# A change to a kernel

A Trainium2 kernel in Tile for eight cores. Each change is traced through the code before it is run; then its result is given, and at the end why.

## The inputs

From the reference program:

~~~python
kernel_name = 'mk_decoder_postln_d1_seqx_r8_6158b8'
~~~

The reference program's inputs, by name, type and shape, before any split over the cores:

~~~text
x: bfloat16 [32, 64, 128]
ctx_1024: bfloat16 [32, 64, 128]
L0_attn_in_proj_w: bfloat16 [384, 128]
L0_attn_in_proj_b: bfloat16 [384]
L0_attn_out_proj_w: bfloat16 [128, 128]
L0_attn_out_proj_b: bfloat16 [128]
L0_xattn_Wq: bfloat16 [128, 128]
L0_xattn_bq: bfloat16 [128]
L0_xattn_Wk: bfloat16 [128, 128]
L0_xattn_bk: bfloat16 [128]
L0_xattn_Wv: bfloat16 [128, 128]
L0_xattn_bv: bfloat16 [128]
L0_xattn_Wo: bfloat16 [128, 128]
L0_xattn_bo: bfloat16 [128]
L0_ffn_sW1: bfloat16 [1, 128, 512]
L0_ffn_sb1: bfloat16 [1, 512]
L0_ffn_sW2: bfloat16 [1, 512, 128]
L0_ffn_sb2: bfloat16 [1, 128]
L0_ffn_rW1: bfloat16 [15, 128, 256]
L0_ffn_rb1: bfloat16 [15, 256]
L0_ffn_rW2: bfloat16 [15, 256, 128]
L0_ffn_rb2: bfloat16 [15, 128]
L0_ffn_gW: bfloat16 [128, 15]
L0_ffn_gb: bfloat16 [15]
~~~

## The kernel

This version passes the check below. Lines that stand in the diff are not repeated here, as marked.

~~~python
from concourse import mybir
import numpy as np
import ml_dtypes
AF = mybir.ActivationFunctionType
ALU = mybir.AluOpType
AX = mybir.AxisListType
BF = mybir.dt.bfloat16
F32 = mybir.dt.float32
EPS = 1e-5
def input_shard_spec():
    ax = ("core_a", "core_b", "hbm")
    return {"x": (None, ax, None), "ctx_1024": (ax, None, None)}
# ... lines 13 to 411 stand in the diff
~~~

## The check

Each version is built for the chip and then run in the instruction-level simulator with its race detector on. The run must end, and the outputs must be finite and agree with the reference within bounds. A version can fail by a data race, a semaphore race, a deadlock, NaN or inf, wrong values, a read of memory that it has not written, or a refusal by the build. The simulator fills memory that was never written with NaN and refuses most reads of bytes that still belong to an earlier tile. Tile gives a tile its slot at its first write; tiles of one tag take their slots in the order in which the code first writes them, while other ready work may be reordered; a deadlock over slots is found when the kernel is built. The race detector takes semaphore waits and drains, with what follows from them, as order. Queue order serves between TensorE's matmuls and transposes, except in the row-tile case below; on another engine it does not order a compute instruction's write after an earlier compute instruction's read, whatever the distance. It also counts as data races, when nothing orders them, two engines on one PSUM bank and 32-partition quadrant, reads included; two matmuls from different row tiles of one tiling mode into one bank and quadrant; and two Pool instructions in which different Q7 cores both read or both write the same 16 partitions, the cores being counted from each operand's start partition. A wait on an engine's compute instruction covers its earlier compute instructions. Most reads of SBUF or PSUM bytes last written under another tensor's name are refused, padding included.

## Change 1, to the kernel above

~~~diff
--- before.py
+++ after.py
@@ -13,399 +13,449 @@
 def _consts():
     p = np.arange(128)
     ident = np.eye(128)
-    negi = -np.eye(128)
     maskq = ((p[:, None] % 32) // 8 == np.arange(4)[None, :]).astype(np.float64)
-    selq = (p[:, None] % 32 == np.arange(32)[None, :]).astype(np.float64)
-    mask2 = (p[:, None] // 32 == np.arange(4)[None, :]).astype(np.float64)
     sel = np.zeros((128, 8, 32))
     for g in range(4):
         for b in range(8):
             sel[32 * g + b, b, :] = -1.0
-    parts = [ident, negi, maskq, selq, mask2, sel.reshape(128, 256), 2.0 * ident]
+    res = np.eye(128)
+    res[0:127, 127] = -1.0
+    res[127, :] = 0.0
+    parts = [ident, maskq, -ident, sel.reshape(128, 256), res, 2.0 * res]
     return np.concatenate(parts, axis=1).astype(ml_dtypes.bfloat16)
 def kernel(tc, ins, outs):
+    with tc.manual_schedule():
+        _body(tc, ins, outs)
+def _body(tc, ins, outs):
     nc = tc.nc
     out = outs[0]
-    MM = nc.tensor.matmul
+    V, A, G, SP = nc.vector, nc.scalar, nc.gpsimd, nc.sync
     def mm(o, l, r, start=True, stop=True, tp=None):
-        return MM(o, lhsT=l, rhs=r, start=start, stop=stop, skip_group_check=True, tile_position=tp)
-    cnp = _consts()
-    cd = nc.inline_tensor(cnp, name="kconsts")
+        return nc.tensor.matmul(o, lhsT=l, rhs=r, start=start, stop=stop, skip_group_check=True, tile_position=tp)
+    T = nc.tensor.transpose
+    cd = nc.inline_tensor(_consts(), name="kconsts")
     with tc.sbuf_pool(name="sb", bufs=1) as pool, tc.psum_pool(name="ps", bufs=1) as pp:
         def sb(name, shape, dt=BF):
             return pool.tile(shape, dt, name=name)
         def ps(name, shape, bank, dt=F32):
             return pp.tile(shape, dt, name=name, offset=2048 * bank)
-        nc.scalar.preload_act_table_set("natural_log_exp_and_others")
         xs = sb("xs", [128, 2, 128])
         xv = ins["x"].rearrange("s (t b) e -> t b s e", t=2)
-        for t in range(2):
-            nc.sync.dma_start(out=xs[:, t, :], in_=xv[t])
-        ct = sb("ct", [128, cnp.shape[1]])
-        nc.scalar.dma_start(out=ct[:], in_=cd[:, :])
+        ct = sb("ct", [128, 516])
         ws = sb("ws", [128, 3, 128])
-        nc.sync.dma_start(out=ws[:], in_=ins["L0_attn_in_proj_w"].rearrange("(k p) i -> p k i", p=128))
         inb = sb("inb", [1, 384])
-        nc.scalar.dma_start(out=inb[:], in_=ins["L0_attn_in_proj_b"][:].unsqueeze(0))
         cs = sb("cs", [128, 2, 128])
-        nc.sync.dma_start(out=cs[:], in_=ins["ctx_1024"].rearrange("n t e -> (n t) e").rearrange("(t p) e -> p t e", p=128))
         wos = sb("wos", [128, 128])
-        nc.sync.dma_start(out=wos[:], in_=ins["L0_attn_out_proj_w"][:, :])
+        wx = sb("wx", [128, 2, 128])
+        NW = 512 + 3840
+        W = sb("W", [128, NW + 144])
+        Wb = sb("Wb", [128, NW + 144])
+        bxt = sb("bxt", [16, 2, 4, 32])
+        wop = sb("wop", [128, 4, 128])
+        res = sb("res", [128, 2, 128])
         ob = sb("ob", [1, 128])
-        nc.gpsimd.dma_start(out=ob[:], in_=ins["L0_attn_out_proj_b"][:].unsqueeze(0))
-        wx = sb("wx", [128, 3, 128])
-        for i, k in enumerate(("q", "k", "v")):
-            nc.sync.dma_start(out=wx[:, i, :], in_=ins["L0_xattn_W" + k][:, :])
-        bxt = sb("bxt", [16, 3, 4, 32])
-        nc.vector.memset(bxt[:], 0.0)
-        for i, k in enumerate(("q", "k", "v")):
+        rb2 = sb("rb2", [15, 128])
+        w2s = sb("w2s", [128, 4, 128])
+        w2r = sb("w2r", [128, 15, 2, 128])
+        A.dma_start(out=ct[:], in_=cd[:, 0:516])
+        for t in range(2):
+            SP.dma_start(out=xs[:, t, :], in_=xv[t])
+        A.dma_start(out=inb[:], in_=ins["L0_attn_in_proj_b"][:].unsqueeze(0))
+        A.preload_act_table_set("natural_log_exp_and_others")
+        SP.dma_start(out=ws[:], in_=ins["L0_attn_in_proj_w"].rearrange("(k p) i -> p k i", p=128))
+        SP.dma_start(out=wos[:], in_=ins["L0_attn_out_proj_w"][:, :])
+        SP.dma_start(out=cs[:], in_=ins["ctx_1024"].rearrange("n t e -> (n t) e").rearrange("(t p) e -> p t e", p=128))
+        for i, k in enumerate(("k", "v")):
+            SP.dma_start(out=wx[:, i, :], in_=ins["L0_xattn_W" + k][:, :])
+        SP.dma_start(out=W[0:127, NW + 16:NW + 144], in_=ins["L0_xattn_Wq"][0:127, :])
+        SP.dma_start(out=Wb[0:127, NW + 16:NW + 144], in_=ins["L0_xattn_Wq"][127:128, :].to_broadcast([127, 128]))
+        SP.dma_start(out=W[0:127, 0:512], in_=ins["L0_ffn_sW1"][0, 0:127, :])
+        SP.dma_start(out=Wb[0:127, 0:512], in_=ins["L0_ffn_sW1"][0, 127:128, :].to_broadcast([127, 512]))
+        for e0, e1 in ((0, 7), (7, 15)):
+            c = slice(512 + 256 * e0, 512 + 256 * e1)
+            n = e1 - e0
+            SP.dma_start(out=W[0:127, c].rearrange("d (e f) -> d e f", e=n),
+                         in_=ins["L0_ffn_rW1"][e0:e1, 0:127, :].rearrange("e d f -> d e f"))
+            SP.dma_start(out=Wb[0:127, c].rearrange("d (e f) -> d e f", e=n),
+                         in_=ins["L0_ffn_rW1"][e0:e1, 127:128, :].rearrange("e d f -> d e f").to_broadcast([127, n, 256]))
+        SP.dma_start(out=w2s[:], in_=ins["L0_ffn_sW2"][0].rearrange("(p k) d -> p k d", k=4))
+        SP.dma_start(out=w2r[:], in_=ins["L0_ffn_rW2"].rearrange("e (p j) d -> p e j d", j=2))
+        ones = sb("ones", [1, 256])
+        V.memset(ones[:], 1.0)
+        epst = sb("epst", [128, 1], F32)
+        V.memset(epst[:], EPS)
+        mhalf = sb("mhalf", [128, 1], F32)
+        V.memset(mhalf[:], -0.5)
+        nm = sb("nm", [128, 4, 32])
+        V.memset(nm[:], 0.0)
+        vX = sb("vX", [128, 2, 4, 4, 9])
+        V.memset(vX[:, :, :, :, 8:9], 1.0)
+        x1n = sb("x1n", [128, 2, 128])
+        V.memset(x1n[:, :, 127:128], 1.0)
+        x2n = [sb(f"x2n{p}", [128, 128]) for p in range(2)]
+        for p in range(2):
+            V.memset(x2n[p][:, 127:128], 1.0)
+        V.memset(bxt[:], 0.0)
+        wqp = sb("wqp", [128, 16, 32])
+        G.memset(wqp[:], 0.0)
+        G.memset(wop[:], 0.0)
+        G.dma_start(out=ob[:], in_=ins["L0_attn_out_proj_b"][:].unsqueeze(0))
+        G.dma_start(out=W[127:128, NW + 16:NW + 144], in_=ins["L0_xattn_bq"][:].unsqueeze(0))
+        G.dma_start(out=Wb[127:128, NW + 16:NW + 144], in_=cd[127:128, 516:644])
+        for i, k in enumerate(("k", "v")):
             src = ins["L0_xattn_b" + k].rearrange("(c d) -> c d", d=8)
-            nc.gpsimd.dma_start(out=bxt[:, i, :, 0:8], in_=src.unsqueeze(1).to_broadcast([16, 4, 8]))
-        wop = sb("wop", [128, 4, 128])
-        nc.gpsimd.memset(wop[:], 0.0)
+            G.dma_start(out=bxt[:, i, :, 0:8], in_=src.unsqueeze(1).to_broadcast([16, 4, 8]))
+        G.dma_start(out=res[0:127], in_=cd[0:127, 516:772].rearrange("p (a c) -> p a c", a=2))
+        G.dma_start(out=res[127:128, 0, :], in_=ins["L0_xattn_bo"][:].unsqueeze(0))
+        G.dma_start(out=res[127:128, 1, :], in_=ins["L0_ffn_sb2"][:, :])
         wo4 = ins["L0_xattn_Wo"].rearrange("(g c d) e -> g d c e", g=4, c=4)
         for g in range(4):
-            nc.gpsimd.dma_start(out=wop[32 * g:32 * g + 8, :, :], in_=wo4[g])
-        xbo = sb("xbo", [1, 128])
-        nc.gpsimd.dma_start(out=xbo[:], in_=ins["L0_xattn_bo"][:].unsqueeze(0))
-        gw = sb("gw", [128, 15])
-        nc.gpsimd.dma_start(out=gw[:], in_=ins["L0_ffn_gW"][:, :])
-        gb = sb("gb", [1, 15])
-        nc.gpsimd.dma_start(out=gb[:], in_=ins["L0_ffn_gb"][:].unsqueeze(0))
-        sb1 = sb("sb1", [1, 512])
-        nc.gpsimd.dma_start(out=sb1[:], in_=ins["L0_ffn_sb1"][:, :])
-        rb1 = sb("rb1", [1, 15 * 256])
-        nc.gpsimd.dma_start(out=rb1[:], in_=ins["L0_ffn_rb1"].rearrange("e f -> (e f)").unsqueeze(0))
-        sb2 = sb("sb2", [1, 128])
-        nc.gpsimd.dma_start(out=sb2[:], in_=ins["L0_ffn_sb2"][:, :])
-        rb2 = sb("rb2", [15, 128])
-        nc.gpsimd.dma_start(out=rb2[:], in_=ins["L0_ffn_rb2"][:, :])
-        w1s = sb("w1s", [128, 512])
-        nc.sync.dma_start(out=w1s[:], in_=ins["L0_ffn_sW1"][0])
-        w1r = sb("w1r", [128, 15, 256])
-        w2s = sb("w2s", [128, 4, 128])
-        w2r = sb("w2r", [128, 15, 2, 128])
-        nc.sync.dma_start(out=w1r[:], in_=ins["L0_ffn_rW1"].rearrange("e d f -> d e f"))
-        nc.sync.dma_start(out=w2s[:], in_=ins["L0_ffn_sW2"][0].rearrange("(p k) d -> p k d", k=4))
-        nc.sync.dma_start(out=w2r[:], in_=ins["L0_ffn_rW2"].rearrange("e (p j) d -> p e j d", j=2))
+            G.dma_start(out=wop[32 * g:32 * g + 8, :, :], in_=wo4[g])
+        G.dma_start(out=W[0:127, NW:NW + 15], in_=ins["L0_ffn_gW"][0:127, :])
+        G.dma_start(out=Wb[0:127, NW:NW + 15], in_=ins["L0_ffn_gW"][127:128, :].to_broadcast([127, 15]))
+        G.dma_start(out=W[127:128, NW:NW + 15], in_=ins["L0_ffn_gb"][:].unsqueeze(0))
+        G.dma_start(out=W[127:128, 0:512], in_=ins["L0_ffn_sb1"][:, :])
+        G.dma_start(out=W[127:128, 512:NW], in_=ins["L0_ffn_rb1"].rearrange("e f -> (e f)").unsqueeze(0))
+        G.dma_start(out=rb2[:], in_=ins["L0_ffn_rb2"][:, :])
+        def fold(a, b):
+            V.tensor_tensor(W[0:127, a:b], W[0:127, a:b], Wb[0:127, a:b], ALU.subtract)
         ident = ct[:, 0:128]
-        negi = ct[:, 128:256]
-        maskq = ct[:, 256:260]
-        selq = ct[:, 260:292]
-        mask2 = ct[:, 292:296]
-        sel = ct[:, 296:552]
-        ident2 = ct[:, 552:680]
-        ones = sb("ones", [1, 512])
-        nc.vector.memset(ones[:], 1.0)
+        maskq = ct[:, 128:132]
+        negi = ct[:, 132:260]
+        sel = ct[:, 260:516]
         maskf = sb("maskf", [128, 4], F32)
-        nc.vector.tensor_copy(maskf[:], maskq)
-        epst = sb("epst", [128, 1], F32)
-        nc.vector.memset(epst[:], EPS)
-        mhalf = sb("mhalf", [128, 1], F32)
-        nc.vector.memset(mhalf[:], -0.5)
-        pxT = ps("pxT", [128, 256], 4, BF)
-        for t in range(2):
-            nc.tensor.transpose(pxT[:, 128 * t:128 * t + 128], xs[:, t, :], ident)
+        V.tensor_copy(maskf[:], maskq)
         xT = sb("xT", [128, 256])
-        nc.vector.tensor_copy(xT[:], pxT[:])
-        pwT = ps("pwT", [128, 3, 128], 5, BF)
-        for k in range(3):
-            nc.tensor.transpose(pwT[:, k, :], ws[:, k, :], ident)
+        for t in range(2):
+            pxT = ps(f"pxT{t}", [128, 128], 4 if t == 0 else 2, BF)
+            T(pxT[:], xs[:, t, :], ident)
+            V.tensor_copy(xT[:, 128 * t:128 * t + 128], pxT[:])
+        pwT = ps("pwT", [128, 2, 128], 5, BF)
+        pwV = ps("pwV", [128, 128], 3, BF)
+        for k in range(2):
+            T(pwT[:, k, :], ws[:, k, :], ident)
+        T(pwV[:], ws[:, 2, :], ident)
         wT = sb("wT", [128, 3, 128])
-        nc.scalar.copy(wT[:], pwT[:])
+        A.copy(wT[:, 0:2], pwT[:])
+        V.tensor_copy(wT[:, 2], pwV[:])
         pQ = ps("pQ", [128, 256], 6)
-        mm(pQ[:], wT[:, 0, :], xT[:], stop=False)
-        mm(pQ[:], inb[:, 0:128], ones[:, 0:256], start=False)
         pK = ps("pK", [128, 256], 7)
-        mm(pK[:], wT[:, 1, :], xT[:], stop=False)
-        mm(pK[:], inb[:, 128:256], ones[:, 0:256], start=False)
         pV = ps("pV", [128, 2, 128], 4)
+        mm(pQ[:], inb[:, 0:128], ones[:, 0:256], stop=False)
+        mm(pK[:], inb[:, 128:256], ones[:, 0:256], stop=False)
+        mm(pQ[:], wT[:, 0, :], xT[:], start=False)
+        mm(pK[:], wT[:, 1, :], xT[:], start=False)
         for bh in range(2):
-            mm(pV[:, bh, :], xT[:, 128 * bh:128 * bh + 128], wT[:, 2, :], start=(bh == 0), stop=False)
-            mm(pV[:, bh, :], ones[:, 0:128], inb[:, 256:384], start=False)
+            mm(pV[:, bh, :], ones[:, 0:128], inb[:, 256:384], start=(bh == 0), stop=False)
+        for bh in range(2):
+            mm(pV[:, bh, :], xT[:, 128 * bh:128 * bh + 128], wT[:, 2, :], start=False)
         kT = sb("kT", [128, 8, 32])
-        nc.scalar.copy(kT[:].rearrange("p b s -> p (b s)"), pK[:])
         qbd = sb("qbd", [128, 8, 4, 32])
-        nc.vector.tensor_tensor(
-            qbd[:, :, 0:2].rearrange("p b h s -> p h b s"),
-            pQ[:].rearrange("p (b s) -> p b s", b=8).unsqueeze(1).to_broadcast([128, 2, 8, 32]),
-            maskq[:, 0:2].unsqueeze(2).unsqueeze(3).to_broadcast([128, 2, 8, 32]), ALU.mult)
+        pQv = pQ[:].rearrange("p (b s) -> p b s", b=8)
+        V.tensor_tensor(qbd[:, :, 0:2].rearrange("p b h s -> p h b s"), pQv.unsqueeze(1).to_broadcast([128, 2, 8, 32]),
+                        maskq[:, 0:2].unsqueeze(2).unsqueeze(3).to_broadcast([128, 2, 8, 32]), ALU.mult)
         for h in (2, 3):
-            nc.scalar.activation(qbd[:, :, h], pQ[:].rearrange("p (b s) -> p b s", b=8), AF.Copy, scale=maskf[:, h:h + 1])
-        vX = sb("vX", [128, 2, 4, 33])
-        nc.gpsimd.memset(vX[:, :, :, 32:33], 1.0)
-        nc.vector.tensor_copy(vX[:, :, :, 0:32], pV[:].rearrange("p a (h c) -> p a h c", h=4))
-        S1 = ps("S1", [128, 4, 512], 0)
+            A.activation(qbd[:, :, h], pQv, AF.Copy, scale=maskf[:, h:h + 1])
+        A.copy(kT[:].rearrange("p b s -> p (b s)"), pK[:])
+        wop_perm = sb("wosp", [128, 4, 4, 8])
+        G.tensor_copy(wop_perm[:], wos[:].rearrange("o (hq h d) -> o h hq d", hq=4, h=4))
+        pcT = ps("pcT", [128, 256], 3, BF)
+        for t in range(2):
+            T(pcT[:, 128 * t:128 * t + 128], cs[:, t, :], ident)
+        cT = sb("cT", [128, 256])
+        V.tensor_copy(cT[:], pcT[:])
+        V.tensor_copy(vX[:, :, :, :, 0:8], pV[:].rearrange("p a (q h d) -> p a q h d", q=4, h=4))
+        S1a = ps("S1a", [128, 4, 512], 0)
         for hq in range(4):
             r = slice(32 * hq, 32 * hq + 32)
             for b in range(8):
-                mm(S1[:, hq, 32 * b:32 * b + 32], qbd[r, b].rearrange("p h s -> p (h s)"), kT[r, b, :], tp=(32 * hq, 0))
-        nm = sb("nm", [128, 4, 32])
-        nc.gpsimd.memset(nm[:], 0.0)
+                mm(S1a[:, hq, 32 * b:32 * b + 32], qbd[r, b].rearrange("p h s -> p (h s)"), kT[r, b, :], tp=(32 * hq, 0))
+        poW = ps("poW", [128, 128], 5, BF)
+        T(poW[:], wop_perm[:].rearrange("o h q d -> o (h q d)"), ident)
+        owT = sb("owT", [128, 128])
+        A.copy(owT[:], poW[:])
+        S1b = ps("S1b", [128, 4, 512], 4)
+        for hq in range(4):
+            r = slice(32 * hq, 32 * hq + 32)
+            for bh in range(2):
+                for b4 in range(4):
+                    b = 4 * bh + b4
+                    mm(S1b[32 * b4:32 * b4 + 32, hq, 128 * bh:128 * bh + 128], kT[r, b, :],
+                       qbd[r, b].rearrange("p h s -> p (h s)"), start=(bh == 0), stop=False, tp=(32 * hq, 32 * b4))
         for a in range(2):
-            nc.vector.tensor_reduce(
-                nm[:, 2 * a:2 * a + 2, 0:8],
-                S1[:, 2 * a:2 * a + 2, 0:256].rearrange("p q (b k) -> p q b k", k=32), AX.X, ALU.max)
-        pnT = ps("pnT", [128, 128], 5, BF)
-        nc.tensor.transpose(pnT[:], nm[:].rearrange("p q b -> p (q b)"), ident)
+            V.tensor_reduce(nm[:, 2 * a:2 * a + 2, 0:8],
+                            S1a[:, 2 * a:2 * a + 2, 0:256].rearrange("p q (b k) -> p q b k", k=32), AX.X, ALU.max)
+        pnT = ps("pnT", [128, 128], 0, BF)
+        T(pnT[:], nm[:].rearrange("p q b -> p (q b)"), ident)
         nmT = sb("nmT", [128, 128])
-        nc.vector.tensor_copy(nmT[:], pnT[:])
+        V.tensor_copy(nmT[:], pnT[:])
         pT = sb("pT", [128, 4, 256])
         for hq in range(4):
             r = slice(32 * hq, 32 * hq + 32)
             for bh in range(2):
                 for b4 in range(4):
                     b = 4 * bh + b4
-                    mm(S1[32 * b4:32 * b4 + 32, hq, 256 + 128 * bh:384 + 128 * bh], kT[r, b, :],
-                       qbd[r, b].rearrange("p h s -> p (h s)"), start=(bh == 0), stop=False, tp=(32 * hq, 32 * b4))
-            for bh in range(2):
-                for b4 in range(4):
-                    b = 4 * bh + b4
-                    mm(S1[32 * b4:32 * b4 + 32, hq, 256 + 128 * bh:384 + 128 * bh], sel[r, 32 * b:32 * b + 32],
+                    mm(S1b[32 * b4:32 * b4 + 32, hq, 128 * bh:128 * bh + 128], sel[r, 32 * b:32 * b + 32],
                        nmT[r, :], start=False, tp=(32 * hq, 32 * b4))
         for a in range(2):
-            nc.scalar.activation(pT[:, 2 * a:2 * a + 2, :], S1[:, 2 * a:2 * a + 2, 256:512], AF.Exp, scale=8.0 ** -0.5)
-        A1 = ps("A1", [128, 4, 512], 4)
-        for b4 in range(4):
-            r = slice(32 * b4, 32 * b4 + 32)
+            A.activation(pT[:, 2 * a:2 * a + 2, :], S1b[:, 2 * a:2 * a + 2, 0:256], AF.Exp, scale=8.0 ** -0.5)
+        V.tensor_tensor(wqp[:, :, 0:8], W[:, NW + 16:NW + 144].rearrange("e (c d) -> e c d", d=8),
+                        Wb[:, NW + 16:NW + 144].rearrange("e (c d) -> e c d", d=8), ALU.subtract)
+        fold(0, 2304)
+        A1 = ps("A1", [128, 4, 512], 0)
+        for hq in range(4):
             for bh in range(2):
-                for hq in range(4):
-                    o = (bh * 4 + hq) * 33
-                    mm(A1[:, b4, o:o + 33], pT[r, hq, 128 * bh:128 * bh + 128], vX[r, bh, hq, :], tp=(32 * b4, 0))
-        Av = A1[:, :, 0:264].rearrange("p b (g c) -> p b g c", c=33)
+                o = (bh * 4 + hq) * 9
+                for h in range(4):
+                    for b4 in range(4):
+                        r = slice(32 * b4, 32 * b4 + 32)
+                        mm(A1[32 * h:32 * h + 32, b4, o:o + 9], pT[r, hq, 128 * bh + 32 * h:128 * bh + 32 * h + 32],
+                           vX[r, bh, hq, h, :], tp=(32 * b4, 32 * h))
+        pY = [ps(f"pY{t}", [128, 128], 4 + t) for t in range(2)]
+        for t in range(2):
+            mm(pY[t][:], xT[:, 128 * t:128 * t + 128], ident, stop=False)
+            mm(pY[t][:], ones[:, 0:128], ob[:], start=False, stop=False)
+        Av = A1[:, :, 0:72].rearrange("p b (t q c) -> p b t q c", t=2, q=4)
         rc = sb("rc", [128, 4, 8], F32)
-        nc.vector.reciprocal(rc[:], Av[:, :, :, 32])
-        rm = sb("rm", [128, 32, 4], F32)
-        nc.vector.tensor_tensor(rm[:], rc[:].rearrange("p b g -> p (b g)").unsqueeze(2).to_broadcast([128, 32, 4]),
-                                mask2.unsqueeze(1).to_broadcast([128, 32, 4]), ALU.mult)
-        om = sb("om", [128, 4, 8, 4, 8])
-        pO = ps("pO", [128, 8, 32], 0)
-        for b4 in range(4):
-            nc.vector.tensor_tensor(om[:, b4], Av[:, b4, :, 0:32].rearrange("p g (h d) -> p g h d", h=4),
-                                    rm[:, 8 * b4:8 * b4 + 8, :].unsqueeze(3).to_broadcast([128, 8, 4, 8]), ALU.mult)
-            for bh in range(2):
-                mm(pO[:, 4 * bh + b4, :], om[:, b4, 4 * bh:4 * bh + 4].rearrange("p g h d -> p (g h d)"), selq,
-                   start=(b4 == 0 and bh == 0))
-        oT = sb("oT", [128, 256])
-        nc.scalar.copy(oT[:], pO[:].rearrange("p b s -> p (b s)"))
-        poW = ps("poW", [128, 128], 3, BF)
-        nc.tensor.transpose(poW[:], wos[:], ident)
-        owT = sb("owT", [128, 128])
-        nc.scalar.copy(owT[:], poW[:])
-        def layernorm(y, T, dst, st_name, on_act=False):
-            st = sb(st_name + "s", [128, T, 6], F32)
-            mv = sb(st_name + "m", [128, T, 2], F32)
-            for t in range(T):
-                nc.vector.bn_stats(st[:, t, :], y[t])
-                nc.vector.bn_aggr(mv[:, t, :], st[:, t, :])
-            rs = sb(st_name + "r", [128, T], F32)
-            if on_act:
-                nc.scalar.activation(rs[:], mv[:, :, 1], AF.Ln, bias=epst[:])
-                nc.scalar.activation(rs[:], rs[:], AF.Exp, scale=-0.5)
-            else:
-                ve = sb(st_name + "v", [128, T], F32)
-                nc.vector.tensor_scalar(ve[:], mv[:, :, 1], EPS, None, ALU.add)
-                nc.gpsimd.tensor_tensor(rs[:], ve[:], mhalf[:].to_broadcast([128, T]), ALU.pow)
-            for t in range(T):
-                nc.vector.tensor_scalar(dst[t], y[t], mv[:, t, 0:1], rs[:, t:t + 1], ALU.subtract, ALU.mult)
-        pY = ps("pY", [128, 2, 128], 1)
-        for t in range(2):
-            mm(pY[:, t, :], xT[:, 128 * t:128 * t + 128], ident, start=(t == 0), stop=False)
-            mm(pY[:, t, :], ones[:, 0:128], ob[:], start=False, stop=False)
-        for t in range(2):
-            mm(pY[:, t, :], oT[:, 128 * t:128 * t + 128], owT[:], start=False)
-        x1n = sb("x1n", [128, 2, 128])
-        layernorm([pY[:, 0, :], pY[:, 1, :]], 2, [x1n[:, 0, :], x1n[:, 1, :]], "l1", on_act=True)
-        px1 = ps("px1", [128, 256], 2, BF)
-        for t in range(2):
-            nc.tensor.transpose(px1[:, 128 * t:128 * t + 128], x1n[:, t, :], ident)
+        V.reciprocal(rc[:], Av[:, :, :, :, 8].rearrange("p b t q -> p b (t q)"))
+        om = sb("om", [128, 2, 4, 4, 8])
+        oT = sb("oT", [128, 2, 128])
+        for t in range(2):
+            V.tensor_tensor(om[:, t], Av[:, :, t, :, 0:8],
+                            rc[:, :, 4 * t:4 * t + 4].unsqueeze(3).to_broadcast([128, 4, 4, 8]), ALU.mult)
+            V.transpose(oT[:, t, :], om[:, t].rearrange("p b q d -> p (b q d)"))
+            mm(pY[t][:], oT[:, t, :], owT[:], start=False)
+        def heads8(pt, wsrc, src, bias=None, m=8):
+            if bias is not None:
+                for k in range(2):
+                    mm(pt[:, 8 * k:8 * k + 8, :], bias, ct[0:16, 8 * k:8 * k + 8].unsqueeze(2).to_broadcast([16, 8, 64]), stop=False)
+            for c in range(16):
+                for j in range(4):
+                    mm(pt[32 * j:32 * j + m, c, :], wsrc[:, m * c:m * c + m], src(j),
+                       start=(bias is None and c % 8 == 0), tp=(0, 32 * j))
+        cTv = cT[:].rearrange("e (n hh j r) -> e n hh j r", n=4, hh=4, j=4)
+        csrc = lambda j: cTv[:, :, :, j, :].rearrange("e n hh r -> e (n hh) r")
+        pKx = ps("pKx", [128, 16, 64], 0)
+        heads8(pKx, wx[:, 0], csrc, bxt[:, 0].rearrange("c j d -> c (j d)"))
+        st = sb("l1s", [128, 2, 6], F32)
+        mv = sb("l1m", [128, 2, 2], F32)
+        rs = sb("l1r", [128, 2], F32)
+        for t in range(2):
+            V.bn_stats(st[:, t, :], pY[t][:])
+            V.bn_aggr(mv[:, t, :], st[:, t, :])
+            A.activation(rs[:, t:t + 1], mv[:, t, 1:2], AF.Ln, bias=epst[:])
+            A.activation(rs[:, t:t + 1], rs[:, t:t + 1], AF.Exp, scale=-0.5)
         x1s = sb("x1s", [128, 256])
-        nc.vector.tensor_copy(x1s[:].rearrange("p (s b) -> p s b", b=8), px1[:].rearrange("p (b s) -> p s b", b=8))
+        x1sv = x1s[:].rearrange("e (s b) -> e b s", b=8)
+        px1 = [ps(f"px1{t}", [128, 128], 6 + t, BF) for t in range(2)]
+        for t in range(2):
+            V.tensor_scalar(x1n[:, t, 0:127], pY[t][:, 0:127], mv[:, t, 0:1], rs[:, t:t + 1], ALU.subtract, ALU.mult)
+            T(px1[t][:], x1n[:, t, :], ident)
+            cp = A.copy if t == 0 else V.tensor_copy
+            cp(x1sv[:, 4 * t:4 * t + 4, :], px1[t][:].rearrange("e (b s) -> e b s", b=4))
         x1r = sb("x1r", [128, 8, 32])
         with tc.collective(replica_groups=[list(range(8))], shared_outs=[x1r[:]], sems=1) as cc:
             cc.remote_dma_broadcast_einops(x1r[:], x1s[:], remote_sem=cc.sems[0], rearrange="R p (S c) -> S p R c")
             cc.wait_inc(cc.sems[0], 16, acquire=[x1r[:]])
-        pcT = ps("pcT", [128, 256], 3, BF)
-        for t in range(2):
-            nc.tensor.transpose(pcT[:, 128 * t:128 * t + 128], cs[:, t, :], ident)
-        cT = sb("cT", [128, 256])
-        nc.vector.tensor_copy(cT[:], pcT[:])
-        def heads8(i, pt, src):
-            for k in range(2):
-                mm(pt[:, 8 * k:8 * k + 8, :], bxt[:, i].rearrange("c j d -> c (j d)"),
-                   ct[0:16, 8 * k:8 * k + 8].unsqueeze(2).to_broadcast([16, 8, 64]), stop=False)
-            for c in range(16):
-                for j in range(4):
-                    mm(pt[32 * j:32 * j + 8, c, :], wx[:, i, 8 * c:8 * c + 8], src(j), start=False, tp=(0, 32 * j))
-        def evac2(dst, src):
-            d = dst[:].rearrange("p g c r -> p c g r")
-            s = src[:].rearrange("p c (g r) -> p c g r", r=4)
-            nc.scalar.copy(d[:, 0:8], s[:, 0:8])
-            nc.vector.tensor_copy(d[:, 8:16], s[:, 8:16])
-        cTv = cT[:].rearrange("e (n hh j r) -> e n hh j r", n=4, hh=4, j=4)
-        pKx = ps("pKx", [128, 16, 64], 4)
-        heads8(1, pKx, lambda j: cTv[:, :, :, j, :].rearrange("e n hh r -> e (n hh) r"))
+        pVx = ps("pVx", [128, 16, 64], 2)
+        heads8(pVx, wx[:, 1], csrc, bxt[:, 1].rearrange("c j d -> c (j d)"))
+        def pm(t):
+            return t.rearrange("p c (g r) -> p c g r", r=4)
         kx = sb("kx", [128, 16, 16, 4])
-        evac2(kx, pKx)
-        pVx = ps("pVx", [128, 16, 64], 6)
-        heads8(2, pVx, lambda j: cTv[:, :, :, j, :].rearrange("e n hh r -> e (n hh) r"))
         v8 = sb("v8", [128, 16, 16, 4])
-        evac2(v8, pVx)
-        pVT = ps("pVT", [128, 2, 4, 128], 4, BF)
+        qx = sb("qx", [128, 16, 16, 4])
+        A.copy(kx[:].rearrange("p g c r -> p c g r"), pm(pKx[:]))
+        A.copy(v8[:].rearrange("p g c r -> p c g r"), pm(pVx[:]))
+        fold(2304, NW + 15)
+        x1tok = sb("x1tok", [128, 4, 8, 8])
+        G.tensor_copy(x1tok[:], x1r[:].rearrange("e R (n b) -> e n R b", n=4))
+        x1v = x1r[:].rearrange("e (hh jl) (n jh r) -> e hh jl n jh r", jl=2, n=4, jh=2)
+        pQx = ps("pQx", [128, 16, 64], 4)
+        heads8(pQx, wqp[:].rearrange("e c d -> e (c d)"),
+               lambda j: x1v[:, :, j // 2, :, j % 2, :].rearrange("e hh n r -> e n hh r"), m=32)
+        pVT = ps("pVT", [128, 2, 4, 128], 7, BF)
         for n in range(4):
             p, n2 = n // 2, n % 2
             for hh in range(4):
-                nc.tensor.transpose(pVT[64 * n2:64 * n2 + 64, p, hh, :], v8[:, 4 * n + hh].rearrange("p c r -> p (c r)"), ident)
+                T(pVT[64 * n2:64 * n2 + 64, p, hh, :], v8[:, 4 * n + hh].rearrange("p c r -> p (c r)"), ident)
+        qd = qx[:].rearrange("p g c r -> p c g r")
+        A.copy(qd[:, :, 0:8], pm(pQx[:])[:, :, 0:8])
+        V.tensor_copy(qd[:, :, 8:16], pm(pQx[:])[:, :, 8:16])
         vx = sb("vx", [128, 2, 4, 4, 32])
-        nc.vector.tensor_copy(vx[:].rearrange("p a h j d -> p a h (j d)"), pVT[:])
-        x1v = x1r[:].rearrange("e (hh jl) (n jh r) -> e hh jl n jh r", jl=2, n=4, jh=2)
-        pQx = ps("pQx", [128, 16, 64], 4)
-        heads8(0, pQx, lambda j: x1v[:, :, j // 2, :, j % 2, :].rearrange("e hh n r -> e n hh r"))
-        qx = sb("qx", [128, 16, 16, 4])
-        evac2(qx, pQx)
-        S2 = ps("S2", [128, 4, 2, 4, 64], 0)
+        A.copy(vx[:].rearrange("p a h j d -> p a h (j d)"), pVT[:])
         kxv = kx[:].rearrange("p (n hh) c r -> p n hh (c r)", n=4)
         qxv = qx[:].rearrange("p (n hh) c r -> p n hh (c r)", n=4)
+        S2 = [ps(f"S2{p}", [128, 4, 512], 4 * p) for p in range(2)]
+        S2v = [S2[p][:, :, 0:256].rearrange("p j (h t) -> p j h t", h=4) for p in range(2)]
+        E = [sb(f"E{p}", [128, 4, 4, 64]) for p in range(2)]
+        En = [sb(f"En{p}", [128, 4, 4, 64]) for p in range(2)]
+        mx = sb("mx", [128, 2, 64])
+        lnd = sb("lnd", [128, 2, 64], F32)
+        rcx = sb("rcx", [128, 2, 64])
         for p in range(2):
             for n2 in range(2):
                 n = 2 * p + n2
                 for hh in range(4):
                     for j in range(4):
                         r = slice(32 * j, 32 * j + 8)
-                        mm(S2[64 * n2:64 * n2 + 64, j, p, hh, :], kxv[r, n, hh], qxv[r, n, hh],
-                           start=(p == 0 and hh == 0), stop=False, tp=(32 * j, 64 * n2))
-        mx = sb("mx", [128, 2, 64])
-        E = sb("E", [128, 4, 2, 4, 64])
-        En = sb("En", [128, 4, 2, 4, 64])
-        lnd = sb("lnd", [128, 2, 64], F32)
-        rcx = sb("rcx", [128, 2, 64])
-        for p in range(2):
-            nc.vector.tensor_reduce(mx[:, p, :], S2[:, :, p].rearrange("p j h t -> p t j h"), AX.XY, ALU.max)
+                        mm(S2v[p][64 * n2:64 * n2 + 64, j, hh, :], kxv[r, n, hh], qxv[r, n, hh],
+                           start=(hh == 0), stop=False, tp=(32 * j, 64 * n2))
+        for p in range(2):
+            V.tensor_reduce(mx[:, p, :], S2v[p].rearrange("p j h t -> p t j h"), AX.XY, ALU.max)
             for j in range(4):
-                mm(S2[:, j, p], negi, mx[:, p, :].unsqueeze(1).to_broadcast([128, 4, 64]), start=False)
-            nc.scalar.activation(E[:, :, p].rearrange("p j h t -> p j (h t)"),
-                                 S2[:, :, p].rearrange("p j h t -> p j (h t)"), AF.Exp, scale=128.0 ** -0.5)
-        pD = ps("pD", [128, 2, 64], 4)
-        for p in range(2):
+                mm(S2v[p][:, j], negi, mx[:, p, :].unsqueeze(1).to_broadcast([128, 4, 64]), start=False)
+            A.activation(E[p][:].rearrange("p j h t -> p j (h t)"), S2[p][:, :, 0:256], AF.Exp, scale=128.0 ** -0.5)
+        for p in range(2):
+            pD = ps(f"pD{p}", [128, 64], 4 * p)
             for i in range(16):
-                mm(pD[:, p, :], ident, E[:, i // 4, p, i % 4, :], start=(i == 0), stop=(i == 15))
-            nc.scalar.activation(lnd[:, p, :], pD[:, p, :], AF.Ln)
-            nc.scalar.activation(rcx[:, p, :], lnd[:, p, :], AF.Exp, scale=-1.0)
-            nc.vector.tensor_tensor(En[:, :, p], E[:, :, p],
-                                    rcx[:, p, :].unsqueeze(1).unsqueeze(1).to_broadcast([128, 4, 4, 64]), ALU.mult)
-        A2 = ps("A2", [128, 2, 2, 256], 6)
+                mm(pD[:], ident, E[p][:, i // 4, i % 4, :], start=(i == 0), stop=(i == 15))
+            A.activation(lnd[:, p, :], pD[:], AF.Ln)
+            A.activation(rcx[:, p, :], lnd[:, p, :], AF.Exp, scale=-1.0)
+            V.tensor_tensor(En[p][:], E[p][:], rcx[:, p, :].unsqueeze(1).unsqueeze(1).to_broadcast([128, 4, 4, 64]), ALU.mult)
+        A.preload_act_table_set("gelu_and_others")
         obx = sb("obx", [128, 2, 4, 2, 16, 4])
-        x1tok = sb("x1tok", [128, 4, 8, 8])
-        nc.gpsimd.tensor_copy(x1tok[:], x1r[:].rearrange("e R (n b) -> e n R b", n=4))
-        x2T = []
+        A2 = [ps(f"A2{p}", [128, 2, 512], 4 * p + 1) for p in range(2)]
+        py = [ps(f"py{p}", [128, 128], 4 * p + 3) for p in range(2)]
         for p in range(2):
             for h in range(16):
                 j, hh = h % 4, h // 4
                 for n2 in range(2):
                     r = slice(64 * n2, 64 * n2 + 64)
                     for g in range(4):
-                        mm(A2[32 * g:32 * g + 32, n2, p, 16 * h:16 * h + 16], vx[r, p, hh, j, :],
-                           En[r, j, p, hh, 16 * g:16 * g + 16], tp=(64 * n2, 32 * g))
-            for n2, eng in ((0, nc.scalar.copy), (1, nc.vector.tensor_copy)):
+                        mm(A2[p][32 * g:32 * g + 32, n2, 16 * h:16 * h + 16], vx[r, p, hh, j, :],
+                           En[p][r, j, hh, 16 * g:16 * g + 16], tp=(64 * n2, 32 * g))
+            mm(py[p][:], x1tok[:, 2 * p:2 * p + 2].rearrange("e n R b -> e (n R b)"), res[:, 0, :], stop=False)
+            for n2, eng in ((0, A.copy), (1, V.tensor_copy)):
                 eng(obx[:, p, :, n2].rearrange("q c h r -> q h c r"),
-                    A2[:, n2, p, :].rearrange("q (h c r) -> q h c r", h=16, c=4))
-            py = ps(f"py{p}", [128, 128], 5)
-            mm(py[:], x1tok[:, 2 * p:2 * p + 2].rearrange("e n R b -> e (n R b)"), ident, stop=False)
-            mm(py[:], ones[:, 0:128], xbo[:], start=False, stop=False)
+                    A2[p][:, n2, 0:256].rearrange("q (h c r) -> q h c r", h=16, c=4))
+        mvs = {}
+        def ln_stats(name, y):
+            s_ = sb(name + "s", [128, 6], F32)
+            m_ = sb(name + "m", [128, 2], F32)
+            r_ = sb(name + "r", [128, 1], F32)
+            V.bn_stats(s_[:], y)
+            V.bn_aggr(m_[:], s_[:])
+            G.tensor_scalar(r_[:], m_[:, 1:2], EPS, None, ALU.add)
+            G.tensor_tensor(r_[:], r_[:], mhalf[:], ALU.pow)
+            mvs[name] = (m_, r_)
+        def ln_apply(name, dst, y):
+            m_, r_ = mvs[name]
+            V.tensor_scalar(dst, y, m_[:, 0:1], r_[:], ALU.subtract, ALU.mult)
+        for p in range(2):
             for c in range(4):
-                mm(py[:], obx[:, p, c].rearrange("q n h r -> q (n h r)"), wop[:, c, :], start=False, stop=(c == 3))
-            x2n = sb(f"x2n{p}", [128, 128])
-            layernorm([py[:]], 1, [x2n[:]], f"l2{p}")
-            px2 = ps(f"px2{p}", [128, 128], 4, BF)
-            nc.tensor.transpose(px2[:], x2n[:], ident)
-            x2 = sb(f"x2T{p}", [128, 128])
-            nc.vector.tensor_copy(x2[:], px2[:])
-            x2T.append(x2)
-        every = sb("every", [128, 8, 2, 128])
-        w1sv = w1s[:].rearrange("d (p k) -> d k p", k=4)
-        sb1v = sb1[:].rearrange("o (p k) -> o k p", k=4)
-        w1rv = w1r[:].rearrange("d e (p j) -> d e j p", j=2)
-        rb1v = rb1[:].rearrange("o (e p j) -> o e j p", e=15, j=2)
+                mm(py[p][:], obx[:, p, c].rearrange("q n h r -> q (n h r)"), wop[:, c, :], start=False, stop=(c == 3))
+            ln_stats(f"l2{p}", py[p][:])
+        x2T = [sb(f"x2T{p}", [128, 128]) for p in range(2)]
+        def x2_finish(p):
+            ln_apply(f"l2{p}", x2n[p][:, 0:127], py[p][:, 0:127])
+            px2 = ps(f"px2{p}", [128, 128], 4 * p, BF)
+            T(px2[:], x2n[p][:], ident)
+            V.tensor_copy(x2T[p][:], px2[:])
+        gate = [sb(f"gate{p}", [128, 16], F32) for p in range(2)]
+        gT = [sb(f"gT{p}", [15, 128]) for p in range(2)]
+        def router(p):
+            pl = ps(f"pl{p}", [128, 16], 4)
+            mm(pl[:, 0:15], x2T[p][:], W[:, NW:NW + 15])
+            m8 = sb(f"m8{p}", [128, 8], F32)
+            V.max(m8[:], pl[:, 0:15])
+            nm8 = sb(f"nm8{p}", [128, 1], F32)
+            V.tensor_scalar(nm8[:], m8[:, 0:1], -0.5, None, ALU.mult)
+            msk = sb(f"msk{p}", [128, 15], F32)
+            V.tensor_scalar(msk[:], pl[:, 0:15], m8[:, 2:3], None, ALU.is_ge)
+            th = sb(f"th{p}", [128, 15], F32)
+            A.activation(th[:], pl[:, 0:15], AF.Tanh, bias=nm8[:], scale=0.5)
+            den = sb(f"den{p}", [128, 15], F32)
+            V.tensor_scalar(den[:], th[:], -1.0, 1.0, ALU.mult, ALU.add)
+            V.reciprocal(den[:], den[:])
+            ex = sb(f"ex{p}", [128, 15], F32)
+            V.scalar_tensor_tensor(ex[:], th[:], 1.0, den[:], ALU.add, ALU.mult)
+            sm = sb(f"sm{p}", [128, 1], F32)
+            V.tensor_reduce(sm[:], ex[:], AX.X, ALU.add)
+            V.reciprocal(sm[:], sm[:])
+            V.scalar_tensor_tensor(gate[p][:, 0:15], ex[:], sm[:], msk[:], ALU.mult, ALU.mult)
+            gbf = sb(f"gbf{p}", [128, 15])
+            V.tensor_copy(gbf[:], gate[p][:, 0:15])
+            return gbf
+        def gate_T(p, gbf):
+            pg = ps(f"pg{p}", [128, 128], 4, BF)
+            T(pg[0:15, :], gbf[:], ident)
+            V.tensor_copy(gT[p][:], pg[0:15, :])
+        w1sv = W[:, 0:512].rearrange("d (p k) -> d k p", k=4)
+        w1rv = W[:, 512:NW].rearrange("d (e p j) -> d e j p", e=15, j=2)
         groups = [[("s", k) for k in range(4)] + [("r", e, j) for e in (0, 1) for j in (0, 1)]]
         for e0 in (2, 6, 10, 14):
             groups.append([("r", e, j) for e in range(e0, min(e0 + 4, 15)) for j in (0, 1)])
-        hcount = 0
-        ycount = 0
-        ysend = []
-        for p in range(2):
-            x2 = x2T[p]
-            pl = ps(f"pl{p}", [128, 16], 4)
-            mm(pl[:, 0:15], x2[:], gw[:], stop=False)
-            mm(pl[:, 0:15], ones[:, 0:128], gb[:], start=False)
-            m8 = sb(f"m8{p}", [128, 8], F32)
-            nc.vector.max(m8[:], pl[:, 0:15])
-            nm8 = sb(f"nm8{p}", [128, 1], F32)
-            nc.vector.tensor_scalar(nm8[:], m8[:, 0:1], -0.5, None, ALU.mult)
-            th = sb(f"th{p}", [128, 15], F32)
-            nc.scalar.activation(th[:], pl[:, 0:15], AF.Tanh, bias=nm8[:], scale=0.5)
-            msk = sb(f"msk{p}", [128, 15], F32)
-            nc.vector.tensor_scalar(msk[:], pl[:, 0:15], m8[:, 2:3], None, ALU.is_ge)
-            den = sb(f"den{p}", [128, 15], F32)
-            nc.vector.tensor_scalar(den[:], th[:], -1.0, 1.0, ALU.mult, ALU.add)
-            nc.vector.reciprocal(den[:], den[:])
-            ex = sb(f"ex{p}", [128, 15], F32)
-            nc.vector.scalar_tensor_tensor(ex[:], th[:], 1.0, den[:], ALU.add, ALU.mult)
-            sm = sb(f"sm{p}", [128, 1], F32)
-            nc.vector.tensor_reduce(sm[:], ex[:], AX.X, ALU.add)
-            nc.vector.reciprocal(sm[:], sm[:])
-            gate = sb(f"gate{p}", [128, 16], F32)
-            nc.vector.scalar_tensor_tensor(gate[:, 0:15], ex[:], sm[:], msk[:], ALU.mult, ALU.mult)
-            gbf = sb(f"gbf{p}", [128, 15])
-            nc.vector.tensor_copy(gbf[:], gate[:, 0:15])
-            pg = ps(f"pg{p}", [128, 128], 4, BF)
-            nc.tensor.transpose(pg[0:15, :], gbf[:], ident)
-            gT = sb(f"gT{p}", [15, 128])
-            nc.vector.tensor_copy(gT[:], pg[0:15, :])
-            F = ps(f"F{p}", [128, 128], 5 - p)
-            first = True
-            for gi, grp in enumerate(groups):
-                n = len(grp)
-                H = ps(f"H{p}{gi}", [128, 8, 128], 2 * (hcount % 2))
-                hcount += 1
-                for i, ch in enumerate(grp):
-                    if ch[0] == "s":
-                        w, bb = w1sv[:, ch[1], :], sb1v[:, ch[1], :]
-                    else:
-                        w, bb = w1rv[:, ch[1], ch[2], :], rb1v[:, ch[1], ch[2], :]
-                    mm(H[:, i, :], bb, ones[:, 0:128], start=(i % 4 == 0), stop=False)
-                    mm(H[:, i, :], w, x2[:], start=False)
-                hb = sb(f"hb{p}{gi}", [128, 8, 128])
-                nc.scalar.activation(hb[:, 0:n, :], H[:, 0:n, :], AF.Gelu)
-                exps = []
-                for i, ch in enumerate(grp):
-                    if ch[0] == "s":
-                        mm(F[:], hb[:, i, :], w2s[:, ch[1], :], start=first, stop=False)
-                        first = False
-                    elif ch[2] == 0:
-                        exps.append((ch[1], i))
-                if gi == 0:
-                    mm(F[:], x2[:], ident2, start=False, stop=False)
-                    mm(F[:], ones[:, 0:128], sb2[:], start=False, stop=False)
-                    mm(F[:], gT[:], rb2[:], start=False, stop=False)
-                Y = ps(f"Y{p}{gi}", [128, 4, 128], 6 + ycount % 2)
-                ycount += 1
-                ne = len(exps)
-                for q, (e, i) in enumerate(exps):
-                    mm(Y[:, q, :], hb[:, i, :], w2r[:, e, 0, :], start=(q == 0), stop=False)
-                    mm(Y[:, q, :], hb[:, i + 1, :], w2r[:, e, 1, :], start=False)
-                yg = sb(f"yg{p}{gi}", [128, 4, 128])
-                e0 = exps[0][0]
-                nc.vector.tensor_tensor(yg[:, 0:ne, :], Y[:, 0:ne, :],
-                                        gate[:, e0:e0 + ne].unsqueeze(2).to_broadcast([128, ne, 128]), ALU.mult)
-                for q in range(ne):
-                    mm(F[:], ident, yg[:, q, :], start=False, stop=(gi == len(groups) - 1 and q == ne - 1))
+        NG = len(groups)
+        steps = [(p, g) for p in range(2) for g in range(NG)]
+        hbs, ygs = {}, {}
+        F = [None, None]
+        def up(i):
+            p, g = steps[i]
+            grp = groups[g]
+            H = ps(f"H{i}", [128, 8, 128], 2 * (i % 2))
+            for k, ch in enumerate(grp):
+                w = w1sv[:, ch[1], :] if ch[0] == "s" else w1rv[:, ch[1], ch[2], :]
+                mm(H[:, k, :], w, x2T[p][:], start=(k % 4 == 0))
+            hb = sb(f"hb{i}", [128, 8, 128])
+            A.activation(hb[:, 0:len(grp), :], H[:, 0:len(grp), :], AF.Gelu)
+            hbs[i] = hb
+        def down(i):
+            p, g = steps[i]
+            grp, hb = groups[g], hbs[i]
+            exps = [(ch[1], k) for k, ch in enumerate(grp) if ch[0] == "r" and ch[2] == 0]
+            ne = len(exps)
+            Y = ps(f"Y{i}", [128, 4, 128], 6 + i % 2)
+            for q, (e, k) in enumerate(exps):
+                mm(Y[:, q, :], hb[:, k, :], w2r[:, e, 0, :], start=(q == 0), stop=False)
+                mm(Y[:, q, :], hb[:, k + 1, :], w2r[:, e, 1, :], start=False)
+            if g == 0:
+                F[p] = ps(f"F{p}", [128, 128], 5 - p)
+                mm(F[p][:], x2T[p][:], res[:, 1, :], start=True, stop=False)
+                for k in range(4):
+                    mm(F[p][:], hb[:, k, :], w2s[:, k, :], start=False, stop=False)
+            yg = sb(f"yg{i}", [128, 4, 128])
+            e0 = exps[0][0]
+            V.tensor_tensor(yg[:, 0:ne, :], Y[:, 0:ne, :],
+                            gate[p][:, e0:e0 + ne].unsqueeze(2).to_broadcast([128, ne, 128]), ALU.mult)
+            ygs[i] = (yg, ne)
+        def acc(i):
+            p, g = steps[i]
+            yg, ne = ygs[i]
+            for q in range(ne):
+                mm(F[p][:], ident, yg[:, q, :], start=False)
+            if g == 1:
+                mm(F[p][:], gT[p][:], rb2[:], start=False)
+        every = [sb(f"every{p}", [64, 8, 256]) for p in range(2)]
+        ov = out.rearrange("(R p n) (u two) e -> p (n u) R (two e)", R=8, p=2, two=2)
+        def finish(p):
+            ln_stats(f"l3{p}", F[p][:])
             yo = sb(f"yo{p}", [128, 128])
-            layernorm([F[:]], 1, [yo[:]], f"l3{p}")
-            ysend.append(yo)
-        ov = out.rearrange("(R p n) t e -> p (n t) R e", R=8, p=2)
-        with tc.collective(replica_groups=[list(range(8))], shared_outs=[every[:]], sems=2) as cc:
-            for p in range(2):
-                cc.remote_dma_broadcast_einops(every[:, :, p, :], ysend[p][:], remote_sem=cc.sems[p], repeat="R p f -> S p R f")
-                cc.wait_inc(cc.sems[p], 16, acquire=[every[:, :, p, :]])
-            for p in range(2):
-                nc.sync.dma_start(out=ov[p], in_=every[:, :, p, :])
+            ln_apply(f"l3{p}", yo[:], F[p][:])
+            with tc.collective(replica_groups=[list(range(8))], shared_outs=[every[p][:]], sems=1) as cc:
+                cc.remote_dma_broadcast_einops(every[p][:], yo[:], remote_sem=cc.sems[0], repeat="R (p two) f -> S p R (two f)",
+                                               sizes={"two": 2})
+                cc.wait_inc(cc.sems[0], 16, acquire=[every[p][:]])
+                SP.dma_start(out=ov[p], in_=every[p][:])
+        gb_ = [None, None]
+        x2_finish(0)
+        up(0)
+        up(1)
+        gb_[0] = router(0)
+        x2_finish(1)
+        for i in range(2, len(steps) + 2):
+            if i == 2:
+                gate_T(0, gb_[0])
+            if i == 4:
+                gb_[1] = router(1)
+            if i == 5:
+                gate_T(1, gb_[1])
+            if i < len(steps):
+                up(i)
+            if 0 <= i - 1 < len(steps) and i >= 2:
+                if i == 2:
+                    down(0)
+                down(i - 1)
+            if 0 <= i - 2 < len(steps):
+                acc(i - 2)
+                if steps[i - 2][1] == NG - 1:
+                    finish(steps[i - 2][0])
~~~

### Trace

1. The hunks, in order.
   - `_consts`: drops `selq` and `mask2`, adds `res` and `2.0 * res`.
   - `kernel`: `_body` runs under `tc.manual_schedule()`.
   - Loads: new `W`, `Wb`, `res`, `wqp` and `x1n`/`x2n` memsets; the `nm`/`vX` memsets move to VectorE; DMAs reordered.
   - Self-attention: S1 split into S1a (banks 0-3) and S1b (4-7); A1 with column tiles, 9-wide `vX`, `V.transpose`, `wop_perm`.
   - Cross-attention: `heads8` with `m=32` for Q, per-p S2, pD, A2 and py.
   - FFN: `fold`, `up`/`down`/`acc` pipeline.
   - Output: `every[p]` is `[64, 8, 256]`, one collective per p, `repeat="R (p two) f -> S p R (two f)"`.

2. Constants. The widths are 128 + 4 + 128 + 256 = 516, then `res` at 516:644 and `2*res` at 644:772. The slices of `ct` (0:128, 128:132, 132:260, 260:516) match, and `cd[0:127, 516:772]` covers both res matrices. `cd[127:128, 516:644]` is row 127 of `res`, which is zero.

3. Is the fold algebra right? A normalised row sums to 0, so x127 = -sum(x0..x126). Column 127 of `x1n` and `x2n` is memset to 1.0, and only 0:127 are overwritten. Then x·W + b = sum over d<127 of x_d(W_d - W_127) + 1·b, with the bias in row 127 of `W`. `x @ res` gives x_m for m<127, -sum for column 127, plus the row loaded from `xattn_bo` or `sb2`. The FFN residual keeps its factor 2. bf16 rounding of 127 terms puts roughly 0.02 on channel 127, larger than elsewhere but small beside values near 1.

4. Is every byte of `W` written before it is read? Rows 0:127: 0:512 from sW1, e 0..6 at 512:2304, e 7..14 at 2304:4352, gate at 4352:4367, Wq at 4368:4496. Row 127 takes sb1, rb1, gb and bq. `Wb` matches on rows 0:127 and has row 127 only for Wq, where `wqp` reads all 128 partitions. Column 4367 is unwritten, but the folds stop at `NW + 15` = 4367. Closed. The folds (0,2304) and (2304,4367) both precede `router` and `up` in program order.

5. Slot order under program order, by bank. pxT0 (4) is copied before pV (4). pwV (3) is copied before pcT (3). S1a (0-3) follows the copies of pxT1 (2) and pcT (3). S1b (4-7) follows the readers of pV, poW, pQ and pK. pnT (0) follows both reduces, and A1 follows the pnT copy. pY (4, 5) follows both Exp reads. pKx (0, 1) and pVx (2, 3) follow the `om` reads; px1 takes 6 and 7. pQx (4, 5) follows the x1n writes; pVT (7) follows the px1[1] copy. S2[0] and S2[1] follow the kx, v8, qx and vx copies. pD, A2 and py follow the Exp. No first write stands before the last reader of the older tile.

6. FFN banks. px2{0} (0) is copied before H0 (0, 1); A2[0] (1, 2) and py[0] (3) are read before H1 (2, 3). Bank 4 runs pl0, px2{1}, pg0, pl1 (i=4), pg1 (i=5), F1 (`down(5)` at i=6). Y0 (6) and F0 (5) follow the obx copies of A2[1]; Y1 (7) follows the last read of py[1]. At i=2: up(2), down(0), down(1), acc(0); in the middle, i=6: up(6), down(5), acc(4), finish(0); at the end, i=11: acc(9), finish(1). H alternates 0/2, with its Gelu always earlier. Is `gate[1]` written before down(5)? router(1) is issued at i=4. Yes. No cycle.

7. Written bits. S1b: `start=(bh == 0)` per quadrant b4 in bank hq; bh=1 finds cleared columns and overwrites; sel adds later. A1 uses start everywhere and accumulates nothing. pQx: `c % 8 == 0` starts each bank in each quadrant j, and m=32 writes all 32 partitions, so the padding holds zeros from `wqp`. S2 starts at hh=0 per n2 half, its banks now separate per p. H starts at k=0 and k=4. Y starts at q=0. The Trainium skill's PSUM page states that one start clears bits over the whole bank and that clear columns are overwritten; q=1 therefore overwrites and q=0 has already been summed. F starts with the res matmul before any acc.

8. Could two row tiles meet in one bank? S1a and S1b: row tile hq, bank hq. A1: row tile b4, bank b4, column tile h. S2: row tile j, bank j. A2: row tile n2, bank 4p+1+n2. One row tile per bank each time; the negi matmuls come after the max read. ScalarE and VectorE split A2 by n2; pQx they split by g, so both read banks 4 and 5. Shared pQ, pQx and pl reads fall to Tile's bank dependencies.

9. Attention layout. A1[32h+s, b4, (bh,hq)] holds eight values and a denominator in column 8. `om` divides. `V.transpose` works in 32x32 blocks, giving oT[32h+8q+d, t, 32*b4+s]. `wop_perm` orders the columns h, q, d, and its transpose owT has the same rows. The contraction matches, so the block-only transpose is what is wanted. `vX` slices have five dims, but steps 144, 36 and 9 merge into 32 of 9.

10. Pool work: `G.tensor_scalar` and the `pow` use SBUF [128,1] operands from partition 0, with no PSUM. V subtracts operands from one quadrant. `preload_act_table_set("gelu_and_others")` comes after the last Exp and Ln; Tanh gets its load from the build if the set lacks it.

11. The last collective. `yo` rows are (n, t), with t = 2u + two. The destination partition is (n u), 64 of them, with (two f) = 256. `ov` splits the output the same way, with n step 8192 = 32·256. Values agree if the source is walked as written. But that source view has dim 0 stepping two partitions and `two` stepping one. The Trainium skill's DMA page says a later dim stepping partitions mis-addresses on an SBUF side. Does the einops call lower to one such pattern or to separate transfers? Its lowering is not printed; `sizes={"two": 2}` fits a helper that splits. This stays open as the main risk.

12. Semaphores: each collective has its own semaphore and a wait of 16, the same count as each broadcast half had. Each core sends before it waits, and p=0 finishes before p=1 sends, so no circular wait between cores appears.

13. Weighing: no certain fault was met. The riskiest new access is the split-partition source of the final broadcast, supported only by matching shapes; next is rounding on channel 127. Slots, bits and row tiles are closed by steps 5 to 8. The forecast is a pass, with wrong values or a refusal at step 11 the likeliest alternatives.

Verdict before the run: it passes the check (chance of passing: 69 in 100).

### Result

The version passed the check.

## Why change 1 passed

A near version read memory that it had not written, or went out of bounds:

~~~text
concourse.bass_interp.WorkerFailure: Worker process crashed during simulation: 1 (exit code 1), 2 (exit code 1), 3 (exit code 1), 4 (exit code 1), 5 (exit code 1), 7 (exit code 1), 8 (exit code 1)
Worker 1 raised RuntimeError: Attempt to read data for psum tensor pQx_641 (id: 20) accessed memory that's potentially conflicting with
- S1b_252 (line 41, id: 11)
- pY0_457 (line 41, id: 14)
- pY1_458 (line 41, 
~~~

From that version to this one:

~~~diff
--- before.py
+++ after.py
@@ -97,7 +97,10 @@
             V.memset(x2n[p][:, 127:128], 1.0)
         V.memset(bxt[:], 0.0)
+        wqp = sb("wqp", [128, 16, 32])
+        G.memset(wqp[:], 0.0)
         G.memset(wop[:], 0.0)
         G.dma_start(out=ob[:], in_=ins["L0_attn_out_proj_b"][:].unsqueeze(0))
         G.dma_start(out=W[127:128, NW + 16:NW + 144], in_=ins["L0_xattn_bq"][:].unsqueeze(0))
+        G.dma_start(out=Wb[127:128, NW + 16:NW + 144], in_=cd[127:128, 516:644])
         for i, k in enumerate(("k", "v")):
             src = ins["L0_xattn_b" + k].rearrange("(c d) -> c d", d=8)
@@ -197,5 +200,6 @@
         for a in range(2):
             A.activation(pT[:, 2 * a:2 * a + 2, :], S1b[:, 2 * a:2 * a + 2, 0:256], AF.Exp, scale=8.0 ** -0.5)
-        fold(NW + 16, NW + 144)
+        V.tensor_tensor(wqp[:, :, 0:8], W[:, NW + 16:NW + 144].rearrange("e (c d) -> e c d", d=8),
+                        Wb[:, NW + 16:NW + 144].rearrange("e (c d) -> e c d", d=8), ALU.subtract)
         fold(0, 2304)
         A1 = ps("A1", [128, 4, 512], 0)
@@ -222,5 +226,5 @@
             V.transpose(oT[:, t, :], om[:, t].rearrange("p b q d -> p (b q d)"))
             mm(pY[t][:], oT[:, t, :], owT[:], start=False)
-        def heads8(pt, wsrc, src, bias=None):
+        def heads8(pt, wsrc, src, bias=None, m=8):
             if bias is not None:
                 for k in range(2):
@@ -228,5 +232,5 @@
             for c in range(16):
                 for j in range(4):
-                    mm(pt[32 * j:32 * j + 8, c, :], wsrc[:, 8 * c:8 * c + 8], src(j),
+                    mm(pt[32 * j:32 * j + m, c, :], wsrc[:, m * c:m * c + m], src(j),
                        start=(bias is None and c % 8 == 0), tp=(0, 32 * j))
         cTv = cT[:].rearrange("e (n hh j r) -> e n hh j r", n=4, hh=4, j=4)
@@ -268,5 +272,6 @@
         x1v = x1r[:].rearrange("e (hh jl) (n jh r) -> e hh jl n jh r", jl=2, n=4, jh=2)
         pQx = ps("pQx", [128, 16, 64], 4)
-        heads8(pQx, W[:, NW + 16:NW + 144], lambda j: x1v[:, :, j // 2, :, j % 2, :].rearrange("e hh n r -> e n hh r"))
+        heads8(pQx, wqp[:].rearrange("e c d -> e (c d)"),
+               lambda j: x1v[:, :, j // 2, :, j % 2, :].rearrange("e hh n r -> e n hh r"), m=32)
         pVT = ps("pVT", [128, 2, 4, 128], 7, BF)
         for n in range(4):
~~~

The fragile place is the evacuation of `pQx`. The two `qd` copies read `pm(pQx[:])` on all 128 partitions. pQx lies in banks 4 and 5, where `S1b` and then `pY0` and `pY1` lay.

The old Q projection ran through `heads8` with a bias matmul whose stationary `bxt` slice is 128 columns wide, so every partition was written. `pKx` and `pVx` still have it. For Q the bias is folded into row 127 of the weights, and only the 16 by 4 head matmuls write.

In the near version those wrote `pt[32 * j:32 * j + 8, c, :]`, 8 partitions of each 32. The other 96 still belonged to older tiles. The message, which is cut off after pY1, names S1b, pY0 and pY1. The reading instruction is not printed, but the two copies are the only reads of `pQx` in the code.

Here `wqp` is zeroed by `G.memset(wqp[:], 0.0)`, its first 8 columns per head are filled, and `m=32` writes all 32 partitions. The subtraction reads 128 rows of `Wb`, and its row 127 comes from the zero row of `cd`.

The deciding rule, from the check's text and the message, is that most reads of bytes last written under another tensor's name are refused. `qxv[r, n, hh]` uses only the 8 real partitions, so stale padding would not have reached the output; a chip run is not run.

The trace in hindsight. The forecast was right. Step 7 decided it: "m=32 writes all 32 partitions, so the padding holds zeros from `wqp`", with step 4 supplying row 127 of `Wb`. Neither says that the copies read all 128 partitions, and step 13 ranks other places as riskier.

Step 12: `cc.wait_inc` itself holds no engine; the conclusion that no circular wait appears stands. The recounts hold: columns 2304, 4352, 4367 and 4496, the bank lists, the trips at i=2, 6 and 11, and the n step of 8192.

Step 11 rested on the unprinted lowering of the final broadcast; the result settles that doubt for the simulator. Its doubt about rounding on channel 127 (step 3) is settled within the check's bounds. Step 10's Tanh table load was a guess about the build.

To carry over. When a bias matmul that wrote a whole PSUM tile is folded away, compare the partitions the remaining matmuls write with those the evacuating copy reads, padding included.
